# A change to a kernel

A Trainium2 kernel in raw Bass. Each change is traced through the code before it is run; then its result is given, and at the end why.

## The inputs

From the reference program:

~~~python
kernel_name = 'mk_conv_seq_d2_conv_nhwc512_r4_3c9ce2'
~~~

The reference program's inputs, by name, type and shape:

~~~text
x: float32 [4, 32, 32, 128]
L0_conv_attn_mask: float32 [16, 64, 64]
L0_conv_norm1_g: float32 [128]
L0_conv_norm1_b: float32 [128]
L0_conv_qkv_w: float32 [384, 128]
L0_conv_qkv_b: float32 [384]
L0_conv_proj_w: float32 [128, 128]
L0_conv_proj_b: float32 [128]
L0_conv_norm2_g: float32 [128]
L0_conv_norm2_b: float32 [128]
L0_conv_fc1_w: float32 [1024, 128]
L0_conv_fc1_b: float32 [1024]
L0_conv_fc2_w: float32 [128, 512]
L0_conv_fc2_b: float32 [128]
L1_conv_Wq: float32 [128, 16]
L1_conv_bq: float32 [16]
L1_conv_Wk: float32 [128, 16]
L1_conv_bk: float32 [16]
L1_conv_Wv: float32 [128, 128]
L1_conv_bv: float32 [128]
L1_conv_gamma: float32 [1]
~~~

## The kernel

This version passes the check below. Parts that the changes do not touch are left out, as marked.

~~~python
from contextlib import ExitStack
import concourse.bass as bass
import numpy as np
from concourse import mybir
F32 = mybir.dt.float32
F16 = mybir.dt.float16
BF16 = mybir.dt.bfloat16
ALU = mybir.AluOpType
ACT = mybir.ActivationFunctionType
AX = mybir.AxisListType
B, H, W, DIM = 4, 32, 32, 128
WIN, SHIFT = 8, 4
HEADS, HD = 16, 8
NWIN = (H // WIN) * (W // WIN)
WTOK = WIN * WIN
PAIRS = NWIN * B // 2
TOK = B * H * W
CHUNK = 512
CHUNKS = TOK // CHUNK
# ... lines 20 to 25 stand in the diff
EPS = 1e-5
WSCALE = 64.0
MSCALE = 256.0
RSCALE = 1024.0
ROWS = 32
HP = HEADS // 2
MAXROW = 3 * HD
BUFS = 4
def at(start, size):
    return bass.ds(start, size)
def build(nc, t):
    ctx = ExitStack()
    with ctx:
        def sb(name, shape, dt=F32):
            return ctx.enter_context(nc.sbuf_tensor(name, shape, dt))
        def sem(name):
            return ctx.enter_context(nc.semaphore(name))
        qkv_w = sb("qkv_w", [128, 3 * DIM])
        qkv_b = sb("qkv_b", [33, 3 * DIM])
        g1b1 = sb("g1b1", [128, 4])
        gains = sb("gains", [128, 4])
        w_scaled = sb("w_scaled", [128, 2 * HIDDEN])
        b_sum = sb("b_sum", [33, 3 * DIM])
        qkv_w16 = sb("qkv_w16", [128, 2, 3 * DIM], F16)
        qkv_b16 = sb("qkv_b16", [33, 3 * DIM], F16)
        sel33 = sb("sel33", [33, 128], F16)
        rope = sb("rope", [128, 2, 2, HD])
        ident = sb("ident", [128, 128])
        ident16 = sb("ident16", [128, 128], F16)
        identb = sb("identb", [128, 128], BF16)
        proj_w = sb("proj_w", [128, DIM])
        proj_ws = sb("proj_ws", [128, DIM])
        proj_w16 = sb("proj_w16", [128, 2, DIM], F16)
        proj_b = sb("proj_b", [128, DIM])
        fc1_w = sb("fc1_w", [128, 2 * HIDDEN])
        fc1_w16 = sb("fc1_w16", [128, 2, 2 * HIDDEN], F16)
        fc1_b = sb("fc1_b", [128, 2 * HBLK])
# ... lines 63 to 68 stand in the diff
        wv = sb("wv", [128, DIM])
        ln_const = sb("ln_const", [128, 3, TPC])
        mask_max = sb("mask_max", [128, 1])
        mask_any = sb("mask_any", [128, 1])
        x_all = sb("x_all", [128, PAIRS, DIM])
        a_all = sb("a_all", [128, PAIRS, 2, HP, HD])
        ah = sb("ah", [128, 2, TPC, 128], F16)
        al = sb("al", [128, 2, TPC, 128], F16)
        a_t = sb("a_t", [128, 2, TPC, 2, 128], F16)
        xb = sb("xb", [128, 2, TPC, DIM])
        x1 = sb("x1", [128, 2, TPC, DIM])
        stats2 = sb("stats2", [128, 2, TPC, 6])
        mv2 = sb("mv2", [128, 2, TPC, 2])
        veps2 = sb("veps2", [128, 2, TPC])
        rstd2 = sb("rstd2", [128, 2, TPC])
        nmean2 = sb("nmean2", [128, 2, TPC])
        nmr2 = sb("nmr2", [128, 2, TPC])
        yn = sb("yn", [128, 2, CHUNK])
        y_t = sb("y_t", [128, 2, 2, CHUNK], F16)
        wait_here = sb("wait_here", [128, 1])
        until_mlp = ExitStack()
        mask_f = until_mlp.enter_context(nc.sbuf_tensor("mask_f", [128, 2, NWIN, WTOK], F32))
        mask16 = until_mlp.enter_context(nc.sbuf_tensor("mask16", [128, 3, 2, NWIN, WTOK], BF16))
        xn_all = until_mlp.enter_context(nc.sbuf_tensor("xn_all", [128, PAIRS, 2, 128], F16))
        v_hi = until_mlp.enter_context(nc.sbuf_tensor("v_hi", [128, 2, HP, 2, 2, HD + 1], F16))
        v_lo = until_mlp.enter_context(nc.sbuf_tensor("v_lo", [128, 2, HP, 2, 2, HD + 1], F16))
        q_rows = until_mlp.enter_context(nc.sbuf_tensor("q_rows", [128, BUFS, HEADS, ROWS], F16))
        k_rows = until_mlp.enter_context(nc.sbuf_tensor("k_rows", [128, 2, HEADS, ROWS], F16))
        k_t = until_mlp.enter_context(nc.sbuf_tensor("k_t", [128, BUFS, 4, 4, 128], F16))
        ps = ctx.enter_context(nc.psum_tensor("ps", [128, 8, 512], F32))
# ... lines 99 to 103 left out
        x_loaded = [sem(f"x_loaded{c}") for c in range(CHUNKS)]
        rows_set = sem("rows_set")
        keys_set = sem("keys_set")
        v_set = sem("v_set")
        gains_ready = sem("gains_ready")
        qkv_w_scaled = sem("qkv_w_scaled")
        qkv_w_hi = sem("qkv_w_hi")
        qkv_w_lo = sem("qkv_w_lo")
        qkv_b_sum = sem("qkv_b_sum")
        qkv_b_ready = sem("qkv_b_ready")
        proj_w_scaled = sem("proj_w_scaled")
        proj_w_hi = sem("proj_w_hi")
        proj_w_lo = sem("proj_w_lo")
        mask_hi = sem("mask_hi")
        mask_rest = sem("mask_rest")
        mask_mid = sem("mask_mid")
        mask_lo = sem("mask_lo")
        mask_top = sem("mask_top")
        mask_summed = sem("mask_summed")
        mask_known = sem("mask_known")
        fc1_b_sum = sem("fc1_b_sum")
        fc1_b_ready = sem("fc1_b_ready")
# ... lines 126 to 132 stand in the diff
        ln_norm = sem("ln_norm")
        ln_hi = sem("ln_hi")
        ln_lo = sem("ln_lo")
        ln_turned = sem("ln_turned")
        ln_ready = sem("ln_ready")
        qk_done = sem("qk_done")
        v_done = sem("v_done")
        rope_done = sem("rope_done")
        vhi_done = sem("vhi_done")
        vlo_done = sem("vlo_done")
        r_done = sem("r_done")
        hi_done = sem("hi_done")
        lo_done = sem("lo_done")
        t1_done = sem("t1_done")
        qt_ready = sem("qt_ready")
        kz_ready = [sem(f"kz_ready{u}") for u in range(2)]
        s_done = sem("s_done")
        max_done = sem("max_done")
        mhi_done = sem("mhi_done")
        mlo_done = sem("mlo_done")
        t2_done = sem("t2_done")
        q2_ready = sem("q2_ready")
# ... lines 155 to 161 left out
        def wait(eng, s, value):
            if not isinstance(value, int) or value > 0:
                eng.wait_ge(s, value)
        block = ctx.enter_context(nc.Block())
        REST = ((fc1_w, "fc1_w"), (fc1_b, "fc1_b"), (fc2_w, "fc2_w"), (ident, "ident"), (proj_b, "proj_b"),
                (cols, "cols"), (fg_w, "fg_w"), (fg_b, "fg_b"), (wv, "wv"))
        REST_LOADS = 16 * len(REST)
        a_hi = sem("a_hi")
        a_lo = sem("a_lo")
        a_turned = sem("a_turned")
        at_ready = sem("at_ready")
        xb_ready = sem("xb_ready")
        prj_done = sem("prj_done")
        x1_ready = sem("x1_ready")
        l2_stats = sem("l2_stats")
        l2_pool = sem("l2_pool")
        l2_rstd = sem("l2_rstd")
        l2_norm = sem("l2_norm")
        l2_hi = sem("l2_hi")
        l2_turned = sem("l2_turned")
        l2_ready = sem("l2_ready")
        gate_done = sem("gate_done")
# ... lines 184 to 189 stand in the diff
        pads_set = sem("pads_set")
        AT_BANK, PRJ_BANK, YT_BANK, OUT_BANK = 4, 5, 0, 7
        GATE_BANK, UP_BANK = (1, 2), (3, 6)
        def in_range(c, lag):
            return not isinstance(c, int) or 0 <= c - lag < CHUNKS
        def mlp_pool(pool):
            def rstd_of(c, u):
                pool.wait_ge(l2_stats, c * 2 + 2)
                wait(pool, l2_norm, c - 1)
                pool.tensor_tensor(veps2[:, u, :], mv2[:, u, :, 1], ln_const[:, 1, :], ALU.add).then_inc(l2_pool, 1)
                pool.tensor_tensor(nmean2[:, u, :], mv2[:, u, :, 0], ln_const[:, 2, :], ALU.mult).then_inc(l2_pool, 1)
                pool.wait_ge(l2_pool, c * 3 + 2)
                pool.tensor_tensor(rstd2[:, u, :], veps2[:, u, :], ln_const[:, 0, :], ALU.pow).then_inc(l2_pool, 1)
                pool.wait_ge(l2_pool, c * 3 + 3)
# ... lines 204 to 210 stand in the diff
                                   ah[:, u].rearrange("p t d -> p (t d)"), ALU.subtract).then_inc(a_lo, 1)
            def residual(c, u):
                pool.wait_ge(rest_loaded, REST_LOADS)
# ... lines 214 to 226 stand in the diff
                if left == 3:
                    residual(0, 0)
                if left == 1:
                    rstd_of(0, 0)
                    pool.wait_ge(fc1_w_hi, 1)
                    pool.tensor_tensor(fc1_w16[:, 1, :], w_scaled[:], fc1_w16[:, 0, :], ALU.subtract).then_inc(fc1_w_lo, 1)
# ... lines 233 to 240 stand in the diff
                    pool.memset(rows, value).then_inc(pads_set, 1)
                pool.wait_ge(pads_set, 5)
            return body, early, pads
        def mlp_pe(pe):
            def fc1(b, v, k):
                if k == 0:
                    pe.wait_ge(l2_ready, b + 1)
                for block_, bank, done, used in ((HBLK + k, GATE_BANK[k % 2], gate_done, silu_done),
                                                 (k, UP_BANK[k % 2], up_done, h_done)):
                    wait(pe, used, b * HBLK + k - 1)
                    for n, (ws, ys) in enumerate(((0, 0), (1, 0), (0, 1))):
                        last = pe.matmul(ps[:, bank, :], fc1_w16[:, ws, 128 * block_:128 * block_ + 128],
                                         y_t[:, v, ys, :], start=(n == 0), stop=(n == 2))
                    last.then_inc(done, 1)
# ... lines 255 to 263 stand in the diff
                for k in range(TPC):
                    for n, (xs, ws) in enumerate(((0, 0), (0, 1), (1, 0))):
                        last = pe.matmul(ps[:, PRJ_BANK, 128 * k:128 * k + 128], a_t[:, u, k, xs, :],
                                         proj_w16[:, ws, :], start=(k == 0 and n == 0), stop=(n == 2),
                                         skip_group_check=True)
                last.then_inc(prj_done, 1)
            def turn_a_waits(c):
                pe.wait_ge(a_lo, c + 1)
                wait(pe, at_ready, c)
            def turn_a(u):
                out = ps[:, AT_BANK, :].bitcast(F16).rearrange("p (t s q) -> p t s q", t=TPC, s=2)
                for s, src in enumerate((ah, al)):
                    for k in range(TPC):
                        for e in range(2):
                            for r in range(2):
                                rows = slice(64 * r, 64 * r + 64)
                                last = pe.transpose(out[rows, k, s, 64 * e:64 * e + 64],
                                                    src[rows, u, k, 64 * e:64 * e + 64], ident16[rows, rows])
                last.then_inc(a_turned, 1)
            def turn_y(c, u):
                pe.wait_ge(l2_norm, c + 1)
                wait(pe, l2_ready, c)
                for k in range(TPC):
                    last = pe.transpose(ps[:, YT_BANK, 128 * k:128 * k + 128], yn[:, u, 128 * k:128 * k + 128], ident[:])
                last.then_inc(l2_turned, 1)
            def body(c, u):
                v = 1 - u
# ... lines 291 to 312 stand in the diff
                if left == 3:
                    turn_a_waits(0)
                    turn_a(0)
                if left == 2:
                    project(0, 0)
                    pe.wait_ge(rest_loaded, REST_LOADS)
                    for k in range(2 * HBLK):
                        last = pe.matmul(ps[:, GATE_BANK[0], k:k + 1], fc1_w[:, 128 * k:128 * k + 128], g1b1[:, 3:4],
                                         start=True, stop=True)
                    last.then_inc(fc1_b_sum, 1)
                if left == 0:
                    turn_y(0, 0)
                    turn_a_waits(1)
                    turn_a(1)
            return body, early
        def mlp_dve(dve):
# ... lines 329 to 336 stand in the diff
                dve.wait_ge(prj_done, c + 1)
                dve.wait_ge(xb_ready, c + 1)
                wait(dve, mlp_done, c - 1)
                dve.scalar_tensor_tensor(out=x1[:, u].rearrange("p t q -> p (t q)"), in0=ps[:, PRJ_BANK, :],
                                         scalar=1.0 / WSCALE, in1=xb[:, u].rearrange("p t q -> p (t q)"),
                                         op0=ALU.mult, op1=ALU.add).then_inc(x1_ready, 1)
                dve.wait_ge(x1_ready, c + 1)
                wait(dve, l2_rstd, c - 1)
                for k in range(TPC):
                    last = dve.bn_stats(stats2[:, u, k, :], x1[:, u, k, :])
                last.then_inc(l2_stats, 1)
            def statistics(c, u):
                dve.wait_ge(l2_stats, c * 2 + 1)
                dve.memset(wait_here[:], 0.0)
                for k in range(TPC):
                    last = dve.bn_aggr(mv2[:, u, k, :], stats2[:, u, k, :])
                last.then_inc(l2_stats, 1)
            def normalise(c, u):
                dve.wait_ge(l2_rstd, c + 1)
                wait(dve, l2_turned, c - 1)
                for k in range(TPC):
                    last = dve.tensor_scalar(yn[:, u, 128 * k:128 * k + 128], x1[:, u, k, :],
                                             rstd2[:, u, k:k + 1], nmr2[:, u, k:k + 1], ALU.mult, ALU.add)
                last.then_inc(l2_norm, 1)
            def turned_a(c, u):
                dve.wait_ge(a_turned, c + 1)
                wait(dve, prj_done, c - 1)
                dve.tensor_copy(a_t[:, u].rearrange("p t s q -> p (t s q)"), ps[:, AT_BANK, :].bitcast(F16))\
                    .then_inc(at_ready, 1)
            def turned_y(c, u):
                dve.wait_ge(l2_turned, c + 1)
                dve.wait_ge(l2_hi, c + 1)
                dve.tensor_tensor(y_t[:, u, 1, :], ps[:, YT_BANK, :], y_t[:, u, 0, :], ALU.subtract)\
                    .then_inc(l2_ready, 1)
            def body(c, u):
                if in_range(c, 0):
                    residual_sum(c, u)
                if in_range(c, 1):
                    hidden(c - 1, 0)
                if in_range(c, 0):
# ... lines 377 to 387 stand in the diff
                    turned_y(c, u)
            def early(left):
                if left == 3:
                    turned_a(0, 0)
                if left == 2:
                    residual_sum(0, 0)
                    statistics(0, 0)
                if left == 1:
                    dve.wait_ge(rest_loaded, REST_LOADS)
                    dve.wait_ge(fc1_b_sum, 1)
                    dve.tensor_tensor(fc1_bias[:], ps[:, GATE_BANK[0], 0:2 * HBLK], fc1_b[:], ALU.add)\
                        .then_inc(fc1_b_ready, 1)
                    dve.wait_ge(fc1_b_ready, 1)
                    dve.tensor_scalar(fc1_bias[:, 0:HBLK], fc1_bias[:, 0:HBLK], WSCALE, None, ALU.mult)\
                        .then_inc(fc1_b_ready, 1)
                    normalise(0, 0)
                if left == 0:
                    turned_y(0, 0)
                    turned_a(1, 1)
            return body, early
        def mlp_act(act):
            def gate(b, k):
                act.wait_ge(gate_done, b * HBLK + k + 1)
# ... lines 411 to 416 stand in the diff
                wait(act, a_lo, c - 1)
                act.activation(ah[:, u].rearrange("p t d -> p (t d)"),
                               a_all[:, at(c * TPC, TPC)].rearrange("p t e h d -> p (t e h d)"), ACT.Copy)\
                    .then_inc(a_hi, 1)
            def high_of_y(c, u):
                act.wait_ge(l2_turned, c + 1)
                act.activation(y_t[:, u, 0, :], ps[:, YT_BANK, :], ACT.Copy).then_inc(l2_hi, 1)
            def body(c, u):
                if in_range(c, 2):
# ... lines 426 to 440 stand in the diff
                if left == 4:
                    high_of_a(0, 0)
                if left == 3:
                    act.wait_ge(rest_loaded, REST_LOADS)
                    act.activation(w_scaled[:], fc1_w[:], ACT.Identity, bias=0.0, scale=gains[:, 2:3])\
                        .then_inc(fc1_w_scaled, 1)
                if left == 2:
                    act.wait_ge(fc1_w_scaled, 1)
                    act.activation(fc1_w16[:, 0, :], w_scaled[:], ACT.Copy).then_inc(fc1_w_hi, 1)
# ... lines 450 to 457 stand in the diff
            def tmp(name, shape, dt=F32):
                return st.enter_context(nc.sbuf_tensor(name, shape, dt))
            stats = tmp("stats", [128, CHUNKS, TPC, 6])
            mv = tmp("mv", [128, CHUNKS, TPC, 2])
            veps = tmp("veps", [128, CHUNKS, TPC])
            rstd = tmp("rstd", [128, CHUNKS, TPC])
            nmean = tmp("nmean", [128, CHUNKS, TPC])
            nmr = tmp("nmr", [128, CHUNKS, TPC])
            warm = tmp("warm", [128, 1])
            xn = tmp("xn", [128, 2, CHUNK])
            xh = tmp("xh", [128, 2, CHUNK], F16)
            xl = tmp("xl", [128, 2, CHUNK], F16)
            mrest = tmp("mrest", [128, 2, NWIN, WTOK])
            ta = tmp("ta", [128, 2, 2, HEADS, HD])
            tb = tmp("tb", [128, 2, 2, HEADS, HD])
            rot = tmp("rot", [128, 2, 2, HEADS, HD])
            qk_t = tmp("qk_t", [128, 2, 2, 4, 128], F16)
            q_t2 = tmp("q_t2", [128, 2, 4, 128], F16)
            e_buf = tmp("e_buf", [128, 2, HEADS, WTOK])
            p_hi = tmp("p_hi", [128, 2, HEADS, WTOK], F16)
            p_lo = tmp("p_lo", [128, 2, HEADS, WTOK], F16)
# ... lines 479 to 482 left out
            v_ps = ps[:, T2_BANK, 256:256 + DIM]
            t1_ps = ps[:, T1_BANK, :].bitcast(F16).rearrange("p (a c q) -> p a c q", a=2, c=4)
            t2_ps = ps[:, T2_BANK, 0:256].bitcast(F16).rearrange("p (c q) -> p c q", c=4)
# ... lines 486 to 534 left out
            def _(pe):
                def ln_turn(c):
                    pe.wait_ge(ln_lo, c + 1)
                    wait(pe, ln_ready, c)
                    out = ps[:, PV_BANK, :].bitcast(F16).rearrange("p (t s q) -> p t s q", s=2, t=TPC)
                    for s, src in enumerate((xh, xl)):
# ... lines 541 to 546 left out
                pe.matmul(ps[0:33, S_BANK, 0:3 * DIM], g1b1[:, 1:2].broadcast_to([128, 33]), qkv_w[:], start=True,
# ... lines 548 to 555 left out
                def project(out, i, cols):
                    for n, (xs, ws) in enumerate(((0, 0), (0, 1), (1, 0))):
                        pe.matmul(out, xn_all[:, at(i, 1), xs, :].rearrange("p a q -> p (a q)"),
                                  qkv_w16[:, ws, cols], start=(n == 0), stop=False, skip_group_check=True)
                    return pe.matmul(out, sel33[:], qkv_b16[:, cols], start=False, stop=True,
                                     skip_group_check=True)
                def masked(bank, w, side, parts):
                    for part in range(parts):
                        for b in range(2):
                            mm = mask16[:, part, side, at(w, 1), :].broadcast_to([128, 8, WTOK])
                            pe.matmul(ps[:, bank + b, :].rearrange("p (h k) -> p h k", h=8), identb[:], mm,
                                      start=(part == 0), stop=False, skip_group_check=True)
                def scores(queries, keys, w, parts):
                    masked(S_BANK, w, 0, parts)
                    for c in range(4):
                        for e in range(2):
                            rows = slice(64 * e, 64 * e + 64)
                            last = pe.matmul(
                                ps[rows, S_BANK + c // 2, 256 * (c % 2):256 * (c % 2) + 256]
                                .rearrange("p (h k) -> p h k", h=4),
                                queries[:, c, rows], keys[:, :, c, rows], start=False, stop=True, skip_group_check=True)
                    return last
                def scores_turned(keys, queries, w, parts):
                    masked(ST_BANK, w, 1, parts)
                    for h in range(HEADS):
                        for e in range(2):
                            rows = slice(64 * e, 64 * e + 64)
                            last = pe.matmul(ps[rows, ST_BANK + h // 8, WTOK * (h % 8):WTOK * (h % 8) + WTOK],
                                             keys[:, h % 4, h // 4, rows], queries[:, h // 4, rows],
                                             start=False, stop=True, skip_group_check=True)
# ... lines 586 to 591 left out
                def body(n, it, r, parts):
                    u = r % 2
                    v = 1 - u
                    if valid(n, -2):
                        wait(pe, rope_done, n + 2)
                        pe.wait_ge(ln_ready, (n + 2) // TPC + 1 if isinstance(n, int) and n < LOOP_FROM else CHUNKS)
                        project(qkv_ps[:, 0:2 * DIM], n + 2, slice(0, 2 * DIM)).then_inc(qk_done, 1)
# ... lines 599 to 611 left out
                    if valid(n, 3):
# ... lines 613 to 615 left out
                        for hp in range(HP):
                            out = pv_ps[:, hp].rearrange("p e r d -> p (e r d)")
                            for k, (p, w) in enumerate(((p_hi, v_hi), (p_hi, v_lo), (p_lo, v_hi))):
                                last = pe.matmul(out, p[:, v, 2 * hp:2 * hp + 2, :].rearrange("p h q -> p (h q)"),
                                                 w[:, v, hp].rearrange("p e r d -> p (e r d)"),
                                                 start=(k == 0 and hp == 0), stop=(k == 2), skip_group_check=True)
                        last.then_inc(pv_done, 1)
                    if valid(n, 1):
                        wait(pe, vlo_done, n - 1)
                        wait(pe, q2_ready, n)
                        project(v_ps, n - 1, slice(2 * DIM, 3 * DIM)).then_inc(v_done, 1)
# ... lines 627 to 646 left out
            def _(dve):
# ... lines 648 to 672 left out
                dve.tensor_scalar(gains[:], g1b1[:], WSCALE, None, ALU.mult).then_inc(gains_ready, 1)
# ... lines 674 to 678 left out
                dve.tensor_tensor(b_sum[:], ps[0:33, S_BANK, 0:3 * DIM], qkv_b[:], ALU.add).then_inc(qkv_b_ready, 1)
                ln_norm_of(2)
                dve.wait_ge(qkv_b_ready, 1)
                dve.tensor_scalar(qkv_b16[:], b_sum[:], WSCALE, None, ALU.mult).then_inc(qkv_b_ready, 1)
                dve.wait_ge(qkv_b_ready, 2)
                dve.scalar_tensor_tensor(out=qkv_b16[32:33, :], in0=b_sum[32:33, :], scalar=WSCALE,
                                         in1=qkv_b16[32:33, :], op0=ALU.mult, op1=ALU.subtract).then_inc(qkv_b_ready, 1)
                dve.wait_ge(mask_hi, 1)
                dve.tensor_tensor(mrest[:, 0], mask_f[:, 0], mask16[:, 0, 0], ALU.subtract).then_inc(mask_rest, 1)
# ... lines 688 to 701 left out
                def body(n, it, r):
                    u = r % 2
                    v = 1 - u
                    if valid(n, -2):
                        dve.wait_ge(qk_done, n + 3)
                        wait(dve, r_done, n + 1)
                        x = qkv_ps[:, 0:2 * DIM].rearrange("p (a h d) -> p a h d", a=2, h=HEADS)
# ... lines 709 to 715 left out
                    if valid(n, 2):
                        dve.wait_ge(vhi_done, n - 1)
                        for e in range(2):
                            rows = slice(64 * e, 64 * e + 64)
                            last = dve.tensor_tensor(
                                v_lo[rows, u, :, e, :, 0:HD], v_ps[rows, :].rearrange("p (h r d) -> p h r d", r=2, d=HD),
                                v_hi[rows, u, :, e, :, 0:HD], ALU.subtract)
                        last.then_inc(vlo_done, 1)
                    if valid(n, 0):
# ... lines 725 to 732 left out
                        dve.scalar_tensor_tensor(out=lo, in0=mx_ps, scalar=-1.0 / MSCALE, in1=hi,
                                                 op0=ALU.mult, op1=ALU.subtract).then_inc(mlo_done, 1)
# ... lines 735 to 748 left out
            def _(act):
# ... lines 750 to 756 left out
                def copy(out, in_):
                    return act.activation(out, in_, ACT.Copy)
# ... lines 759 to 764 left out
                def ln_turned_of(c):
                    act.wait_ge(ln_turned, c + 1)
                    copy(xn_all[:, TPC * c:TPC * c + TPC].rearrange("p t s q -> p (t s q)"),
                         ps[:, PV_BANK, :].bitcast(F16)).then_inc(ln_ready, 1)
# ... lines 769 to 773 left out
                act.activation(w_scaled[:, 0:3 * DIM], qkv_w[:], ACT.Identity, bias=0.0, scale=gains[:, 0:1])\
                    .then_inc(qkv_w_scaled, 1)
                act.wait_ge(qkv_w_scaled, 1)
                copy(qkv_w16[:, 0, :], w_scaled[:, 0:3 * DIM]).then_inc(qkv_w_hi, 1)
# ... lines 778 to 786 left out
                act.activation(proj_ws[:], proj_w[:], ACT.Copy, scale=WSCALE).then_inc(proj_w_scaled, 1)
# ... lines 788 to 819 left out
            def _(pool):
                for k, (part, value) in enumerate(((v_hi[:], 0.0), (v_lo[:], 0.0),
                                                   (v_hi[0:64, :, :, 0, :, HD:HD + 1], WSCALE),
                                                   (v_hi[64:128, :, :, 1, :, HD:HD + 1], WSCALE))):
# ... lines 824 to 837 left out
                def ln_lo_of(c):
# ... lines 839 to 841 left out
                    pool.tensor_tensor(xl[:, c % 2, :], xn[:, c % 2, :], xh[:, c % 2, :], ALU.subtract)\
# ... lines 843 to 849 left out
                pool.tensor_tensor(qkv_w16[:, 1, :], w_scaled[:, 0:3 * DIM], qkv_w16[:, 0, :], ALU.subtract)\
# ... lines 851 to 854 left out
                def norm(c):
                    if c + 1 < CHUNKS:
                        ln_rstd_of(c + 1)
                    if c + 1 == CHUNKS:
                        pool.wait_ge(proj_w_hi, 1)
                        pool.tensor_tensor(proj_w16[:, 1, :], proj_ws[:], proj_w16[:, 0, :], ALU.subtract)\
                            .then_inc(proj_w_lo, 1)
                    if c == EARLY + 2:
                        pool.wait_ge(mask_known, 1)
                        with pool.If(pool.value_load(mask_any[0:1, 0:1].bitcast(mybir.dt.int32)) > 0):
                            pool.tensor_tensor(mrest[:, 1].rearrange("p w k -> p (w k)"),
                                               mask_f[:, 1].rearrange("p w k -> p (w k)"),
                                               mask16[:, 0, 1].rearrange("p w k -> p (w k)"), ALU.subtract)\
# ... lines 868 to 872 left out
                            pool.tensor_tensor(mask16[:, 2].rearrange("p s w k -> p (s w k)"),
                                               mrest[:].rearrange("p s w k -> p (s w k)"),
                                               mask16[:, 1].rearrange("p s w k -> p (s w k)"), ALU.subtract)\
                                .then_inc(mask_lo, 1)
                pool.wait_ge(rows_set, 4)
                def body(n, it, r):
                    u = r % 2
                    k = (r + 2) % BUFS
                    if valid(n, -2):
                        pool.wait_ge(rope_done, n + 3)
                        wait(pool, lo_done, n + 2)
                        pool.tensor_tensor(
                            rot[:, u].rearrange("p a h (s d) -> p (a h) s d", s=2),
                            ta[:, u].rearrange("p a h (s d) -> p (a h) s d", s=2),
                            tb[:, u].rearrange("p a h (s d) -> p (a h) s d", s=2)[:, :, ::-1, :], ALU.add)\
                            .then_inc(r_done, 1)
                    if valid(n, 2):
                        pool.wait_ge(phi_done, n - 1)
                        pool.tensor_tensor(p_lo[:, u], e_buf[:, u], p_hi[:, u], ALU.subtract).then_inc(plo_done, 1)
                    if valid(n, -2):
                        pool.wait_ge(hi_done, n + 3)
                        pool.tensor_tensor(q_rows[:, k, :, 16:24], rot[:, u, 0], q_rows[:, k, :, 0:8], ALU.subtract)
                        pool.memset(q_rows[:, k, :, MAXROW:MAXROW + 2], 0.0)
                        pool.tensor_tensor(k_rows[:, u, :, 8:16], rot[:, u, 1], k_rows[:, u, :, 0:8], ALU.subtract)\
                            .then_inc(lo_done, 1)
                steps(pool, body, mlp_pool(pool)[1], norm=norm, low=ln_lo_of)
# ... lines 899 to 905 stand in the diff
        def mlp_steps(eng, body, pads=lambda: None):
            body(1, 1)
            pads()
            with eng.Fori(1, CHUNKS // 2 - 1) as it:
                for u in range(2):
                    body(it * 2 + u, u)
            for c in range(CHUNKS - 2, CHUNKS + 2):
                body(c, c % 2)
        @block.gpsimd
        def _(pool):
            body, early, pads = mlp_pool(pool)
            mlp_steps(pool, body, pads)
        @block.tensor
# ... lines 919 to 925 stand in the diff
        def _(dve):
            body, early = mlp_dve(dve)
            mlp_steps(dve, body)
        @block.scalar
        def _(act):
            body, early = mlp_act(act)
            act.wait_ge(fc1_b_ready, 2)
            mlp_steps(act, body)
        xg_done = sem("xg_done")
        fg_done = sem("fg_done")
        fg_hi = sem("fg_hi")
        fg_ready = sem("fg_ready")
        v4_done = sem("v4_done")
        v4_ready = sem("v4_ready")
        s4_done = sem("s4_done")
        max4_done = sem("max4_done")
        mh_tmp = sem("mh_tmp")
        mh_ready = sem("mh_ready")
        mq_ready = sem("mq_ready")
        mt_done = sem("mt_done")
        mrow_ready = sem("mrow_ready")
# ... lines 947 to 961 left out
        with ExitStack() as st:
# ... lines 963 to 967 left out
            fgh = tmp("fgh", [64, 2, NB], F16)
            val = tmp("val", [128, 2, 2, BT, DIM], F16)
# ... lines 970 to 972 left out
            eh = tmp("eh", [128, H_BUFS, NB], F16)
            el = tmp("el", [128, H_BUFS, NB], F16)
            e_sum = tmp("e_sum", [128, 2, NB], F16)
# ... lines 976 to 979 left out
            rh = tmp("rh", [128, 2, 2, BT], F16)
# ... lines 981 to 988 left out
            def low_weights(eng, key):
                wait(eng, pv4_done, key - H_BUFS + 1)
                eng.tensor_tensor(el[:, key % H_BUFS, :], e4[:, key % E_BUFS, :], eh[:, key % H_BUFS, :],
                                  ALU.subtract).then_inc(el_done, 1)
# ... lines 993 to 1010 left out
            def _(pe):
                def tokens(b, first, count):
                    return x2_all[:, b].rearrange("p w q -> p (w q)")[:, first:first + count]
                def out4(b, u, m):
# ... lines 1015 to 1017 left out
                    for n, (part, weights) in enumerate(((0, eh), (1, eh), (0, el))):
                        for k in range(2):
                            last = pe.matmul(ps[:, PV4 + k, :], val[:, u, part, m, :],
                                             weights[:, (b * BT + m) % H_BUFS, 512 * k:512 * k + 512],
                                             start=(m == 0 and n == 0), stop=(m == BT - 1 and n == 2),
                                             skip_group_check=True)
# ... lines 1024 to 1030 left out
                def project_v(b):
                    for n in range(BT):
                        last = pe.matmul(ps[:, AUX + n // 4, 128 * (n % 4):128 * (n % 4) + 128],
                                         tokens(b, 128 * n, 128), wv[:], start=(n % 4 == 0), stop=True,
                                         skip_group_check=True)
                    last.then_inc(v4_done, 1)
                pe.wait_ge(x2_done, CHUNKS // 2)
                pe.wait_ge(silu_done, CHUNKS * HBLK)
                pe.wait_ge(h_done, CHUNKS * HBLK)
                project_fg(0, S4, 0, (0,))
                project_fg(1, ST4, 0, (0,))
                pe.wait_ge(x2_done, CHUNKS)
                def body(b, half, u, cur, nxt):
# ... lines 1044 to 1047 left out
                    if cur:
                        pe.wait_ge(mh_ready, b * BT + BT)
                        pe.wait_ge(sum4_done, b * BT + last_use(b, S4))
                        for n in range(BT):
                            last = pe.matmul(ps[64:128, S4 + n // 4, 128 * (n % 4):128 * (n % 4) + 128], mh[:, n, :],
                                             ident16[:], start=(n % 4 == 0), stop=True, skip_group_check=True)
# ... lines 1054 to 1065 left out
                    for n in range(BT):
# ... lines 1067 to 1090 left out
                        if cur and n == 0:
                            pe.wait_ge(rec4_done, b * 3 + 3)
                            wait(pe, div_done, b * 2)
                            for m in range(BT):
                                for k in range(2):
                                    last = pe.matmul(ps[:, PV4 + m // 4, 128 * (m % 4):128 * (m % 4) + 128],
                                                     rh[:, u, k, m:m + 1].broadcast_to([128, 128]), ident16[:],
                                                     start=(m % 4 == 0 and k == 0), stop=(k == 1), skip_group_check=True)
# ... lines 1099 to 1106 left out
            def _(dve):
                dve.wait_ge(pads_set, 5)
                dve.tensor_tensor(gbv[:], cols[:, 1:2], cols[:, 2:3], ALU.mult).then_inc(pads_set, 1)
                dve.tensor_scalar(gamma_s[:], cols[:, 1:2], 1.0 / (RSCALE * VSCALE), None, ALU.mult).then_inc(pads_set, 1)
# ... lines 1111 to 1132 left out
                def body(b, half, u, cur, nxt):
# ... lines 1134 to 1137 left out
                    if nxt:
                        for k, (rows, bank) in enumerate(((f_rows, S4), (g_rows, g_bank(b)))):
                            dve.wait_ge(fg_hi, b * 2 + k + 3)
                            dve.scalar_tensor_tensor(out=rows[0:64, v, :], in0=two(bank, slice(0, 64)),
                                                     scalar=fg_b[:, k:k + 1], in1=fgh[:, k, :], op0=ALU.add,
                                                     op1=ALU.subtract).then_inc(fg_ready, 1)
                    if b >= 1:
                        divided(b - 1, 0, v, True)
                    if nxt:
                        dve.wait_ge(v4_ready, b + 2)
                        dve.scalar_tensor_tensor(out=val[:, v, 1].rearrange("p n d -> p (n d)"), in0=two(AUX),
                                                 scalar=VSCALE, in1=val[:, v, 0].rearrange("p n d -> p (n d)"),
                                                 op0=ALU.mult, op1=ALU.subtract).then_inc(v4_lo, 1)
# ... lines 1151 to 1176 left out
                    if nxt:
# ... lines 1178 to 1182 left out
                        dve.scalar_tensor_tensor(out=rh[:, v, 1, :], in0=rec4[:], scalar=RSCALE, in1=rh[:, v, 0, :],
                                                 op0=ALU.mult, op1=ALU.subtract).then_inc(rec4_done, 1)
                steps(dve, body)
            @block.scalar
            def _(act):
                act.wait_ge(pads_set, 8)
                def body(b, half, u, cur, nxt):
                    v = 1 - u
                    if nxt:
                        for k, bank in enumerate((S4, g_bank(b))):
                            act.wait_ge(fg_done, b * 2 + k + 3)
                            wait(act, fg_ready, b * 2 + 2)
                            act.activation(fgh[:, k, :], two(bank, slice(0, 64)), ACT.Identity,
                                           bias=fg_bm[:, k:k + 1], scale=fg_b[:, 2 + k:3 + k]).then_inc(fg_hi, 1)
                        act.wait_ge(v4_done, b + 2)
                        act.activation(val[:, v, 0].rearrange("p n d -> p (n d)"), two(AUX), ACT.Copy, scale=VSCALE)\
                            .then_inc(v4_ready, 1)
                    for m in range(BT + 1):
# ... lines 1201 to 1204 left out
                        if cur and m == 1:
                            act.wait_ge(r_turned, b + 1)
                            wait(act, div_done, b * 2)
                            act.activation(r_rows[:], two(PV4), ACT.Identity, bias=0.0, scale=gamma_s[:])\
                                .then_inc(rrow_ready, 1)
                        if cur and m == 4:
                            act.activation(xg[:, u, :], x2_all[:, b].rearrange("p w q -> p (w q)"), ACT.Identity,
                                           bias=gbv[:], scale=1.0).then_inc(xg_done, 1)
                        if nxt and m >= 1:
                            act.wait_ge(mq_ready, b * BT + BT + m)
                            wait(act, sum4_done, b * BT + BT + m - 2)
                            act.activation(e_sum[:, m % 2, :], two(s_bank(m - 1, cur)), ACT.Exp, bias=mq[:, m - 1:m],
                                           scale=1.0, accum_out=den[:, v, m - 1:m]).then_inc(sum4_done, 1)
# ... lines 1218 to 1242 left out
def _rope_tables():
# ... lines 1244 to 1248 left out
    cols = np.broadcast_to(ang[None, :, :], (WIN, WIN, d1)).reshape(WTOK, d1)
    a = np.concatenate([rows, cols], 1).astype(np.float32)
# ... lines 1251 to 1253 left out
    table = np.stack([c, s]) / WSCALE
    both = np.stack([table * HD ** -0.5, table], 2)
    both = np.concatenate([both, both], 1)
    return np.ascontiguousarray(both.transpose(1, 0, 2, 3)).astype(np.float32)
def kernel(**inputs):
# ... lines 1259 to 1268 left out
    x = x.reshape(B, nh, WIN, nw, WIN, DIM).transpose(1, 3, 0, 2, 4, 5).reshape(PAIRS, 2 * WTOK, DIM)
    ch = np.arange(DIM).reshape(HP, 2, HD).transpose(1, 0, 2).reshape(DIM)
# ... lines 1271 to 1273 left out
    both = np.stack([mask.transpose(1, 0, 2), mask.transpose(2, 0, 1)], 1)
    fc1_b = L0("fc1_b").reshape(2 * HBLK, 128).T
    zero = np.zeros(DIM, np.float32)
# ... lines 1277 to 1280 left out
    data = {
        "x": x.transpose(1, 0, 2),
        "qkv_w": qkv_w.T,
        "qkv_b": np.broadcast_to(qkv_b, (33, 3 * DIM)),
        "g1b1": np.stack([L0("norm1_g"), L0("norm1_b"), L0("norm2_g"), L0("norm2_b")], 1),
        "ident16": np.eye(128, dtype=np.float16),
        "ident": np.eye(128, dtype=np.float32),
# ... lines 1288 to 1292 left out
        "proj_b": np.broadcast_to(L0("proj_b"), (128, DIM)),
        "fc1_w": L0("fc1_w").T,
        "fc1_b": fc1_b,
        "fc2_w": L0("fc2_w").T.reshape(HBLK, 128, DIM).transpose(1, 0, 2),
        "cols": np.stack([L0("fc2_b"), np.broadcast_to(L1("gamma"), (DIM,)), L1("bv"), zero], 1),
# ... lines 1298 to 1308 left out
    t["out"] = nc.dram_tensor("out", (B, DIM, NB), F32, kind="ExternalOutput").ap()
    build(nc, t)
    got = run_bass_kernel_spmd(nc, [arrays], core_ids=[0]).results[0]["out"]
    y = np.asarray(got).reshape(B, DIM, nh, nw, WIN, WIN).transpose(0, 2, 4, 3, 5, 1).reshape(B, H, W, DIM)
    return np.roll(y, (SHIFT, SHIFT), (1, 2))
~~~

## The check

Each version is built for the chip and then run in the instruction-level simulator with its race detector on. The run must end, and the outputs must be finite and agree with the reference within bounds. A version can fail by a data race, a semaphore race, a deadlock, NaN or inf, wrong values, a read of memory that it has not written, or a refusal by the build. The simulator fills memory that was never written with NaN and refuses most reads of bytes that still belong to an earlier tile.

## Change 1, to the kernel above

~~~diff
--- before.py
+++ after.py
@@ -20,6 +20,7 @@
 TPC = CHUNK // 128
 HIDDEN = 4 * DIM
 HBLK = HIDDEN // 128
+SPLIT = HBLK - 1
 CQK = DIM // 8
 NB = H * W
 BT = NB // 128
@@ -63,6 +64,8 @@
         fc1_bias = sb("fc1_bias", [128, 2 * HBLK])
         fc2_w = sb("fc2_w", [128, HBLK, DIM])
         fc2_ws = sb("fc2_ws", [128, HBLK, DIM])
+        fc2_w16 = sb("fc2_w16", [128, 2, SPLIT, DIM], F16)
+        ident_s = sb("ident_s", [128, 128])
         cols = sb("cols", [128, 4])
         fg_w = sb("fg_w", [128, 2, 64])
         fg_b = sb("fg_b", [64, 4])
@@ -126,7 +129,10 @@
         fc1_w_scaled = sem("fc1_w_scaled")
         fc1_w_hi = sem("fc1_w_hi")
         fc1_w_lo = sem("fc1_w_lo")
-        fc2_w_ready = sem("fc2_w_ready")
+        fc2_w_scaled = sem("fc2_w_scaled")
+        fc2_w_hi = sem("fc2_w_hi")
+        fc2_w_lo = sem("fc2_w_lo")
+        ident_scaled = sem("ident_scaled")
         ln_stats = sem("ln_stats")
         ln_pool = sem("ln_pool")
         ln_rstd = sem("ln_rstd")
@@ -184,6 +190,8 @@
         up_done = sem("up_done")
         silu_done = sem("silu_done")
         h_done = sem("h_done")
+        hh_done = sem("hh_done")
+        hl_done = sem("hl_done")
         h_used = sem("h_used")
         mlp_done = sem("mlp_done")
         x2_done = sem("x2_done")
@@ -204,7 +212,6 @@
                 pool.tensor_tensor(nmr2[:, u, :], nmean2[:, u, :], rstd2[:, u, :], ALU.mult).then_inc(l2_rstd, 1)
             def low_of_a(c, u):
                 pool.wait_ge(a_hi, c + 1)
-                wait(pool, l2_norm, c)
                 wait(pool, a_turned, c - 1)
                 pool.tensor_tensor(al[:, u].rearrange("p t d -> p (t d)"),
                                    a_all[:, at(c * TPC, TPC)].rearrange("p t e h d -> p (t e h d)"),
@@ -214,13 +221,24 @@
                 wait(pool, x1_ready, c - 1)
                 pool.tensor_tensor(xb[:, u], x_all[:, at(c * TPC, TPC)],
                                    proj_b[:].unsqueeze(1).broadcast_to([128, TPC, DIM]), ALU.add).then_inc(xb_ready, 1)
+            def low_of_h(b, k):
+                pool.wait_ge(hh_done, b * SPLIT + k + 1)
+                wait(pool, h_used, b * HBLK)
+                pool.tensor_tensor(hl[:, k, :], hid[:, k, :], hh[:, k, :], ALU.subtract).then_inc(hl_done, 1)
             def body(c, u):
                 if in_range(c, 0):
                     rstd_of(c, u)
-                if in_range(c, -1):
-                    low_of_a(c + 1, 1 - u)
+                if in_range(c, 1):
+                    low_of_h(c - 1, 0)
+                    low_of_h(c - 1, 1)
+                if in_range(c, 0):
+                    pool.wait_ge(l2_norm, c + 1)
+                if in_range(c, 1):
+                    low_of_h(c - 1, 2)
                 if in_range(c, -1):
                     residual(c + 1, 1 - u)
+                if in_range(c, -2):
+                    low_of_a(c + 2, u)
             def early(left):
                 if left == 4:
                     low_of_a(0, 0)
@@ -233,8 +251,12 @@
                     low_of_a(1, 1)
                 if left == 0:
                     residual(1, 1)
+                    pool.wait_ge(fc2_w_hi, 1)
+                    pool.tensor_tensor(fc2_w16[:, 1], fc2_ws[:, 0:SPLIT], fc2_w16[:, 0], ALU.subtract).then_inc(fc2_w_lo, 1)
+                    low_of_a(2, 0)
             def pads():
                 pool.wait_ge(xb_ready, 3)
+                pool.wait_ge(a_lo, 4)
                 for k, (rows, value) in enumerate(((f_rows[64:128], 0.0), (g_rows[64:128], 0.0), (mh[:], 0.0),
                                                    (g_rows[64:65], MSCALE), (g_rows[96:97], 1.0))):
                     wait(pool, pads_set, k)
@@ -255,9 +277,16 @@
             def fc2(b, k):
                 if k == 0:
                     wait(pe, x2_done, b)
-                pe.wait_ge(h_done, b * HBLK + k + 1)
-                pe.matmul(ps[:, OUT_BANK, :], fc2_ws[:, k, :], hid[:, k % 2, :], start=(k == 0), stop=False,
-                          skip_group_check=True).then_inc(h_used, 1)
+                if k == SPLIT:
+                    pe.wait_ge(h_done, b * HBLK + k + 1)
+                    pe.matmul(ps[:, OUT_BANK, :], fc2_ws[:, k, :], hid[:, k, :], start=False, stop=False,
+                              skip_group_check=True).then_inc(h_used, 1)
+                else:
+                    pe.wait_ge(hl_done, b * SPLIT + k + 1)
+                    for n, (ws, h) in enumerate(((0, hh), (1, hh), (0, hl))):
+                        last = pe.matmul(ps[:, OUT_BANK, :], fc2_w16[:, ws, k, :], h[:, k, :],
+                                         start=(k == 0 and n == 0), stop=False, skip_group_check=True)
+                    last.then_inc(h_used, 1)
             def project(c, u):
                 pe.wait_ge(at_ready, c + 1)
                 wait(pe, x1_ready, c)
@@ -291,22 +320,24 @@
                 if in_range(c, 0):
                     project(c, u)
                 if in_range(c, 1):
-                    for k in range(HBLK):
+                    for k in range(HBLK - 1):
                         fc1(c - 1, v, k)
-                        if 1 <= k < HBLK - 1:
-                            fc2(c - 1, k - 1)
                 if in_range(c, -1):
                     turn_a_waits(c + 1)
                 if in_range(c, 1):
-                    fc2(c - 1, HBLK - 2)
+                    fc1(c - 1, v, HBLK - 1)
                 if in_range(c, -1):
                     turn_a(v)
+                if in_range(c, 1):
+                    fc2(c - 1, 0)
+                    fc2(c - 1, SPLIT)
+                    fc2(c - 1, 1)
                 if in_range(c, 0):
                     turn_y(c, u)
                 if in_range(c, 1):
-                    fc2(c - 1, HBLK - 1)
+                    fc2(c - 1, 2)
                     for k in range(TPC):
-                        last = pe.matmul(ps[:, OUT_BANK, 128 * k:128 * k + 128], x1[:, v, k, :], ident[:],
+                        last = pe.matmul(ps[:, OUT_BANK, 128 * k:128 * k + 128], x1[:, v, k, :], ident_s[:],
                                          start=False, stop=True, skip_group_check=True)
                     last.then_inc(mlp_done, 1)
             def early(left):
@@ -329,8 +360,8 @@
             def hidden(b, k):
                 dve.wait_ge(up_done, b * HBLK + k + 1)
                 dve.wait_ge(silu_done, b * HBLK + k + 1)
-                wait(dve, h_used, b * HBLK + k - 1)
-                dve.scalar_tensor_tensor(out=hid[:, k % 2, :], in0=ps[:, UP_BANK[k % 2], :],
+                wait(dve, h_used, b * HBLK)
+                dve.scalar_tensor_tensor(out=hid[:, k, :], in0=ps[:, UP_BANK[k % 2], :],
                                          scalar=fc1_bias[:, k:k + 1], in1=sg[:, k % 2, :], op0=ALU.add,
                                          op1=ALU.mult).then_inc(h_done, 1)
             def residual_sum(c, u):
@@ -377,11 +408,10 @@
                     statistics(c, u)
                 if in_range(c, 1):
                     hidden(c - 1, 1)
+                    hidden(c - 1, 2)
+                    hidden(c - 1, 3)
                 if in_range(c, 0):
                     normalise(c, u)
-                if in_range(c, 1):
-                    hidden(c - 1, 2)
-                    hidden(c - 1, 3)
                 if in_range(c, -1):
                     turned_a(c + 1, 1 - u)
                 if in_range(c, 0):
@@ -411,6 +441,10 @@
                 wait(act, h_done, b * HBLK + k - 1)
                 act.activation(sg[:, k % 2, :], ps[:, GATE_BANK[k % 2], :], ACT.Silu,
                                bias=fc1_bias[:, HBLK + k:HBLK + k + 1], scale=1.0 / WSCALE).then_inc(silu_done, 1)
+            def high_of_h(b, k):
+                act.wait_ge(h_done, b * HBLK + k + 1)
+                wait(act, h_used, b * HBLK)
+                act.activation(hh[:, k, :], hid[:, k, :], ACT.Copy).then_inc(hh_done, 1)
             def high_of_a(c, u):
                 act.wait_ge(norm_done, min(c * TPC + TPC, PAIRS) if isinstance(c, int) else PAIRS)
                 wait(act, a_turned, c - 1)
@@ -426,15 +460,17 @@
                     act.wait_ge(mlp_done, c - 1)
                     act.activation(x2_all[:, :, at(c * 2 - 4, 2), :],
                                    ps[:, OUT_BANK, :].rearrange("p (w b q) -> p b w q", w=2, b=B),
-                                   ACT.Identity, bias=cols[:, 0:1], scale=1.0).then_inc(x2_done, 1)
+                                   ACT.Identity, bias=cols[:, 0:1], scale=1.0 / (WSCALE * WSCALE)).then_inc(x2_done, 1)
                 if in_range(c, 1):
                     gate(c - 1, 0)
                     gate(c - 1, 1)
-                if in_range(c, -1):
-                    high_of_a(c + 1, 1 - u)
-                if in_range(c, 1):
+                    high_of_h(c - 1, 0)
                     gate(c - 1, 2)
+                    high_of_h(c - 1, 1)
                     gate(c - 1, 3)
+                    high_of_h(c - 1, 2)
+                if in_range(c, -2):
+                    high_of_a(c + 2, u)
                 if in_range(c, 0):
                     high_of_y(c, u)
             def early(left):
@@ -450,8 +486,13 @@
                 if left == 1:
                     high_of_a(1, 1)
                     act.activation(fc2_ws[:].rearrange("p k d -> p (k d)"), fc2_w[:].rearrange("p k d -> p (k d)"),
-                                   ACT.Copy, scale=1.0 / WSCALE).then_inc(fc2_w_ready, 1)
+                                   ACT.Copy, scale=WSCALE).then_inc(fc2_w_scaled, 1)
                 if left == 0:
+                    act.wait_ge(fc2_w_scaled, 1)
+                    act.activation(fc2_w16[:, 0].rearrange("p k d -> p (k d)"),
+                                   fc2_ws[:, 0:SPLIT].rearrange("p k d -> p (k d)"), ACT.Copy).then_inc(fc2_w_hi, 1)
+                    act.activation(ident_s[:], ident[:], ACT.Copy, scale=WSCALE * WSCALE).then_inc(ident_scaled, 1)
+                    high_of_a(2, 0)
                     high_of_y(0, 0)
             return body, early
         with ExitStack() as st:
@@ -899,7 +940,9 @@
         until_mlp.close()
         x2_all = sb("x2_all", [128, B, NWIN, WTOK])
         sg = sb("sg", [128, 2, CHUNK])
-        hid = sb("hid", [128, 2, CHUNK])
+        hid = sb("hid", [128, HBLK, CHUNK])
+        hh = sb("hh", [128, SPLIT, CHUNK], F16)
+        hl = sb("hl", [128, SPLIT, CHUNK], F16)
         f_rows = sb("f_rows", [128, 2, NB], F16)
         g_rows = sb("g_rows", [128, 2, NB], F16)
         mh = sb("mh", [128, BT, 64], F16)
@@ -919,7 +962,8 @@
         def _(pe):
             body, early = mlp_pe(pe)
             pe.wait_ge(fc1_w_lo, 1)
-            pe.wait_ge(fc2_w_ready, 1)
+            pe.wait_ge(fc2_w_lo, 1)
+            pe.wait_ge(ident_scaled, 1)
             pe.wait_ge(fc1_b_ready, 2)
             mlp_steps(pe, body)
         @block.vector
~~~

### Trace

1. Hunks, in order.
- `SPLIT = 3` is added.
- `fc2_w16` [128,2,3,128] F16 and `ident_s` [128,128] are added.
- `fc2_w_ready` becomes `fc2_w_scaled`, `fc2_w_hi`, `fc2_w_lo` and `ident_scaled`. `hh_done` and `hl_done` are new.
- `low_of_a` loses its `l2_norm` wait. Pool gains `low_of_h`, and its `low_of_a` moves to chunk c+2.
- Pool `early(0)` gains the low weights and `low_of_a(2, 0)`. `pads` also waits `a_lo` 4.
- `fc2` uses three fp16 products for k 0..2 and fp32 for k=3. PE order becomes fc1 0..2, a waits, fc1 3, turn_a, fc2 0,3,1, turn_y, fc2 2, then the residual through `ident_s`.
- `hid` gets four slots. DVE puts hidden 1,2,3 before `normalise`.
- ACT gains `high_of_h`, moves `high_of_a` to c+2, and scales the output by 1/4096.
- `fc2_ws` is scaled by 64. ACT early work makes `fc2_w16` high, `ident_s` and `high_of_a(2, 0)`.
- `hid`, `hh` and `hl` are allocated after `until_mlp.close()`. PE's start waits change.

2. Constants: TOK is 4096, CHUNKS 8, TPC 4, HBLK 4, PAIRS 32. `mlp_steps` runs c=1, the loop c=2..5, then 6,7,8,9. With a symbolic c, `in_range` is true; the largest shifted chunk is 5+2=7, legal. At c=6, `in_range(6,-2)` is false, so chunk 8 is never touched. Chunks 0,1,2 come from early work and 3 from body(1), so each is made once.

3. Is ah/al overwritten early? Chunk c+2 goes to slot u, last used by chunk c. `wait(act, a_turned, c - 1)` with argument c+2 asks a_turned c+1, which is chunk c turned. The same wait stands in `low_of_a`, and ACT also asks a_lo c+1. For chunk 2 that is a_turned 1, from `turn_a(0)` at left 3. The removed `l2_norm` wait guarded none of `al`, `ah`, `a_all`; `rstd_of` keeps its own. For `a_all`, chunk 2 asks norm_done 12, chunk 3 asks 16, and loop chunks ask 32.

4. Does PE stall before fc1 3? Body c asks a_lo c+2 and at_ready c+1. Pool made low_of_a(c+1) at the end of body c-1, and DVE made turned_a(c) in body c-1. In body(1) the values are 3 and 2, given by `low_of_a(2, 0)` and early `turned_a(1, 1)`. No later work is needed.

5. Cycle through one middle body, c=2, b=1. PE gives fc1 0 and 1. DVE hidden 0 gives h_done 5, which ACT's `high_of_h` 0 asks after gates 0 and 1. PE fc1 2 asks silu_done 5 and h_done 5. ACT gate 2 follows; fc1 3 asks silu_done 6 and h_done 6, from gate 1 and hidden 1. `high_of_h` 1 asks h_done 6, gate 3 gives silu_done 8, and `high_of_h` 2 asks h_done 7. Hidden 3 asks up_done 8 and silu_done 8. None waits on fc2 of this chunk.

6. Pool in that body: rstd asks l2_stats 6, given after statistics, ahead of hidden 1. `low_of_h` 0 and 1 ask hh_done 4 and 5. Then l2_norm 3 comes from `normalise(2)`, whose l2_rstd 3 pool has already issued. `low_of_h` 2 asks hh_done 6. PE fc2 0 asks hl_done 4, fc2 3 asks h_done 8, fc2 1 asks hl_done 5, turn_y asks l2_norm 3, and fc2 2 asks hl_done 6. `x2_done` 1 comes from the head of ACT's body 2, which asks mlp_done 1. Everything is reachable. At c=8 the l2_norm and turn_y parts drop out and no wait on them remains. In c=1, thresholds of 0 are skipped.

7. Are the slots of `hid`, `hh`, `hl` safe? All writers ask h_used b*4. PE raises it four times per chunk, so b*4 means all fc2 of b-1 finished. fc2 0..2 follow hl_done, which follows ACT's and pool's reads of `hid`; slot 3 is read only by PE and counts too. fc2's order 0,3,1,2 does not matter, since only multiples of four are awaited. `sg` keeps `h_done` b*4+k-1, which means hidden k-2 is finished.

8. Early weights. `fc2_ws` is written at left 1; ACT asks `fc2_w_scaled` before reading it. Pool asks `fc2_w_hi`. PE asks `fc2_w_lo` and `ident_scaled`. ACT waited `rest_loaded` at left 3, covering `ident` and `fc2_w`. In `early(0)`, ACT issues the weights first, then chunk 2's high, then `high_of_y`; pool waits in that same order. No inversion.

9. Aliasing. From the base of `until_mlp`, assuming the freed space is reused from that base: mask_f 8192 and mask16 12288 reach 20480; xn_all reaches 36864, v_hi 38016, v_lo 39168, q_rows 43264, k_rows 45312. New: x2_all and sg end at 20480, hid 28672, hh 31744, hl 34816, f_rows 38912, g_rows 43008, mh 44032. Thus `pads` now clears bytes of v_hi, v_lo, q_rows and k_rows, formerly only xn_all. Could PE still be reading them? `pads` follows pool body(1), where `rstd_of` asks l2_stats 4. DVE gives it after `prj_done` 2, raised by PE's `project(1, 1)`, issued after all attention matmuls. The Trainium skill's TensorE page says matmuls finish in program order, so those reads are over, and the writers of these rows precede them. `hid` is first written after the same `prj_done` 2; `hh` and `hl` come later still. The suspicion closes on `dve.wait_ge(prj_done, c + 1)`.

10. PSUM. OUT_BANK 7: the start flag is on k=0, n=0 only and covers 512 columns; all later products have start False, and x2_done b guards reuse. The PSUM page's rule that the first matmul clears the bits and the rest add holds, whatever the operand type. Bank 4 is rewritten after at_ready, bank 0 after l2_ready, and banks 1,2,3,6 keep their waits. Pool touches no PSUM.

11. Values. hid is 64h and the weights are 64w, giving 4096 times the product; x1 passes through 4096 times identity; ACT divides by 4096 and adds the bias. High plus low covers both operands, with only low by low dropped. fp16 holds 64h up to |h| near 1023. Shapes are [128,128] against [128,512].

12. Space. The attention phase grows by 2048 bytes; printed tiles sum to roughly 196 KB against about 208 KiB. The last phase grows by 12288 bytes, and several of its tiles, `E_BUFS` and `H_BUFS` are left out, so its total cannot be formed. Five semaphores more are far from proven trouble.

13. Weighing. No fault was found in order, slots, scale or PSUM. The riskiest new access is pool's `pads` over the former v_hi, q_rows and k_rows bytes, closed by `prj_done` through `l2_stats`. What remains is the unseen space of the last phase. The forecast is a pass.

Verdict before the run: it passes the check (chance of passing: 84 in 100).

### Result

The version passed the check. It also gave the right result on a Trainium2 chip.

## Why change 1 passed

A near version failed with a data race:

~~~text
RaceCondition: Serialization hazard (Pool instruction with Q7 core 4 writing SBUF partitions 64-79 then Pool instruction with Q7 core 0 writing SBUF partitions 64-79): the earlier instruction is Pool instruction #232 and engine Pool is only synchronized with Pool instructions through #231 when the current instruction issues; two Q7 cores both reading, or both writing, the same 16 SBUF partitions at the same time can corrupt data and hang the Pool engine (seen on trn2 hardware). Make the Pool engine wait for the earlier instruction's completion before it issues the current one.
Earlier instruction:
[cut]
~~~

From that version to this one:

~~~diff
--- before.py
+++ after.py
@@ -257,4 +257,5 @@
             def pads():
                 pool.wait_ge(xb_ready, 3)
+                pool.wait_ge(a_lo, 4)
                 for k, (rows, value) in enumerate(((f_rows[64:128], 0.0), (g_rows[64:128], 0.0), (mh[:], 0.0),
                                                    (g_rows[64:65], MSCALE), (g_rows[96:97], 1.0))):
~~~

The easiest place to break is the change of Pool's last instruction before `pads`. In the kernel before the change, body(1) ended with `residual(2, 0)`, and `pool.wait_ge(xb_ready, 3)` awaited exactly that. The change puts `low_of_a(3, 1)` after it. That instruction writes `al` from partition 0, so its core 4 writes partitions 64-79. The first pad, `f_rows[64:128]`, starts at partition 64, so its core 0 writes the same 64-79, and `wait(pool, pads_set, k)` is skipped for k=0.

`pool.wait_ge(a_lo, 4)` closes this: `low_of_a` runs for chunks 0, 1, 2 early and 3 in body(1), four increments.

The near version lacks only that line. Its message gives core 4 then core 0 on 64-79, with Pool synchronised through #231 but not #232. Likely #231 is the residual, #232 `low_of_a(3, 1)` and the later one the `f_rows` memset; the message as printed does not name them.

The GPSIMD page supports its base, that consecutive Pool instructions are no barrier between cores. This version also gave the right result on a chip.

The trace in hindsight. The outcome was reached without the deciding check: step 1 lists "`pads` also waits `a_lo` 4", but no later step asks why. Step 9 tests `pads` only against PE's reads and the earlier writers of the aliased bytes, and step 13 closes it by `prj_done` through `l2_stats`. That orders PE before Pool, but not `low_of_a(3, 1)` before the memset on Pool itself. Recounted, the offsets in step 9, the 2048 and 12288 bytes and the semaphore thresholds agree with the code. Step 9 assumes reuse from the old base, and step 12 rests on a rough sum and left-out tiles; the pass settles that the kernel fits.

To carry over. When a change moves or adds a Pool instruction just before one whose operand starts at another partition, check that a wait covers the completion of the new last instruction, since the old semaphore may cover only the one before it.
